# A change to a kernel

A Trainium2 kernel in Tile for eight cores. Each change is traced through the code before it is run; then its result is given, and at the end why.

## The inputs

From the reference program:

~~~python
kernel_name = 'mk_prb_d2_jaxref_r4_730af6'
~~~

The reference program's inputs, by name, type and shape, before any split over the cores:

~~~text
L0_attn_x: bfloat16 [1, 4096, 256]
L0_attn_W_q: bfloat16 [256, 256]
L0_attn_W_k: bfloat16 [256, 256]
L0_attn_W_v: bfloat16 [256, 256]
L0_attn_W_g: bfloat16 [256, 256]
L0_attn_W_o: bfloat16 [256, 256]
L0_attn_log_decay: bfloat16 [256]
L0_ffn_expert_sel: bfloat16 [16, 256]
L0_ffn_keys: bfloat16 [16, 256, 128]
L0_ffn_values: bfloat16 [16, 128, 256]
L1_attn_Wg: bfloat16 [4, 256, 256]
L1_attn_bg: bfloat16 [4, 256]
L1_attn_Wv: bfloat16 [4, 256, 256]
L1_attn_bv: bfloat16 [4, 256]
L1_attn_Wd: bfloat16 [4, 256, 256]
L1_attn_bd: bfloat16 [4, 256]
L1_attn_gate_W: bfloat16 [256, 4]
L1_ffn_gate_w: bfloat16 [8, 256]
L1_ffn_gate_b: bfloat16 [8]
L1_ffn_expert_bias: bfloat16 [8]
L1_ffn_w1: bfloat16 [8, 256, 1024]
L1_ffn_b1: bfloat16 [8, 1024]
L1_ffn_w2: bfloat16 [8, 1024, 256]
L1_ffn_b2: bfloat16 [8, 256]
~~~

## The kernel

This version passes the check below. Lines that stand in the diff are not repeated here, as marked.

~~~python
from contextlib import ExitStack
# ... lines 2 to 7 stand in the diff
I32 = mybir.dt.int32
A = mybir.AluOpType
ACT = mybir.ActivationFunctionType
AX = mybir.AxisListType
NT = 4
NB = 15
NS = NB * 64
GROUPS = [list(range(8))]
def input_shard_spec():
    return {"L0_attn_x": (None, ("core_a", "core_b", "hbm"), None)}
def kernel(tc, ins, outs):
    nc = tc.nc
    ins = {k: v[:] for k, v in ins.items()}
    out = outs[0]
    x_in = ins["L0_attn_x"]
    pid = nc.vector.partition_id()
    with ExitStack() as st:
        cp = st.enter_context(tc.sbuf_pool(name="const", bufs=1))
        wp = st.enter_context(tc.sbuf_pool(name="work", bufs=1))
        sp = st.enter_context(tc.sbuf_pool(name="stream", bufs=3))
        dp = st.enter_context(tc.tile_pool(name="dram", bufs=1, space=bass.MemoryType.DRAM))
        pm = st.enter_context(tc.psum_pool(name="pm", bufs=4))
        pa = st.enter_context(tc.psum_pool(name="pa", bufs=1))
        ps = st.enter_context(tc.psum_pool(name="ps", bufs=2))
        def sb(shape, dt, name, pool=wp, tag=None):
            return pool.tile(shape, dt, name=name, tag=tag or name)
        def mm(o, l, r, start, stop):
            return nc.tensor.matmul(o, l, r, start=start, stop=stop, skip_group_check=True)
        x = sb([128, NT, 256], BF, "x")
# ... lines 37 to 48 stand in the diff
        ld = sb([128, 1], BF, "ld", cp)
        nc.scalar.dma_start(out=ld[:], in_=ins["L0_attn_log_decay"][0:1].partition_broadcast(128))
        keys = sb([128, 16, 2, 128], BF, "keys", tag="T4a")
        for q in range(2):
# ... lines 53 to 106 stand in the diff
                self.xn = sb([128, NT, 256], BF, name + "xn")
                self.xT = sb([128, 2, 512], BF, name + "xT")
                self.mv = sb([128, NT, 2], F32, name + "mv")
                self.rs = sb([128, NT], F32, name + "rs")
            def stats(self, js):
                for j in js:
                    st6 = sp.tile([128, 6], F32, name="st6")
                    nc.vector.bn_stats(out=st6[:], in_=self.src[:, j])
                    nc.vector.bn_aggr(out=self.mv[:, j], in_=st6[:])
                s = slice(js[0], js[-1] + 1)
                nc.vector.tensor_scalar(out=self.rs[:, s], in0=self.mv[:, s, 1], scalar1=1e-5, scalar2=None, op0=A.add)
                nc.gpsimd.tensor_tensor(out=self.rs[:, s], in0=self.rs[:, s], in1=mhalf[:, s], op=A.pow)
            def norm(self, js, copy):
                for j in js:
                    nc.vector.tensor_scalar(out=self.xn[:, j], in0=self.src[:, j], scalar1=self.mv[:, j, 0:1], scalar2=self.rs[:, j:j + 1], op0=A.subtract, op1=A.mult)
                n = len(js)
                ptt = ps.tile([128, 2, n, 128], BF, name="pt")
                for i, j in enumerate(js):
                    for k in range(2):
                        nc.tensor.transpose(ptt[:, k, i], self.xn[:, j, k::2], ident[:])
                copy(out=self.xT[:, :, js[0] * 128:(js[-1] + 1) * 128], in_=ptt[:].rearrange("p k j t -> p k (j t)"))
        ln1 = LN(x, "a")
        for js in ((0, 1), (2, 3)):
            ln1.stats(js)
# ... lines 131 to 158 stand in the diff
            after_sel(nc.sync.dma_start(out=w1[:, e:e + 2], in_=ins["L1_ffn_w1"][e:e + 2].rearrange("e (p k) f -> p e k f", k=2)))
            after_sel(nc.sync.dma_start(out=w2[:, e:e + 2], in_=ins["L1_ffn_w2"][e:e + 2].rearrange("e (f p) d -> p e f d", p=128)))
        YT = sb([128, 2, 512], BF, "YT")
        gate = sb([128, 2, 512], BF, "gate")
        for o in range(2):
            p = pm.tile([128, 512], F32, name="mm")
            for k in range(2):
                mm(p[:], Msb[:, k, o::2], xT[:, k], start=(k == 0), stop=(k == 1))
            nc.scalar.copy(out=YT[:, o], in_=p[:])
        V = sb([128, NT, 256], BF, "V")
        for j2 in range(2):
            p = pm.tile([128, 2, 256], F32, name="mm")
            for j in range(2):
                for k in range(2):
                    jj = j2 * 2 + j
                    mm(p[:, j], xT[:, k, jj * 128:(jj + 1) * 128], wT["v"][:, k], start=(j == 0 and k == 0), stop=(j == 1 and k == 1))
            nc.vector.tensor_copy(out=V[:, j2 * 2:j2 * 2 + 2], in_=p[:])
        for o in range(2):
            p = pm.tile([128, 512], F32, name="mm")
            for k in range(2):
                mm(p[:], wT["g"][:, k, o * 128:(o + 1) * 128], xT[:, k], start=(k == 0), stop=(k == 1))
            nc.scalar.activation(out=gate[:, o], in_=p[:], func=ACT.Sigmoid)
        ST = sb([128, NT, 128], BF, "ST")
        p = pm.tile([128, NT, 128], F32, name="mm")
        for j in range(NT):
            for k in range(2):
                mm(p[:, j], xT[:, k, j * 128:(j + 1) * 128], YT[:, k, j * 128:(j + 1) * 128], start=(j == 0 and k == 0), stop=(j == NT - 1 and k == 1))
        nc.vector.tensor_tensor(out=ST[:], in0=p[:], in1=dmask[:].unsqueeze(1).broadcast_to([128, NT, 128]), op=A.mult)
        gO = sb([128, 2, 512], BF, "gO")
        for o in range(2):
            p = pm.tile([128, NT, 128], F32, name="mm")
            for j in range(NT):
# ... lines 191 to 230 stand in the diff
        ln2.norm((3,), nc.scalar.copy)
        xn2 = ln2.xn
        U = sb([128, 128], BF, "U", cp)
        nc.gpsimd.affine_select(out=U[:], in_=ones[:], pattern=[[1, 128]], compare_op=A.is_ge, fill=0.0, base=-1, channel_multiplier=-1)
        def iota(shape, dt, name, pattern, base, cm):
            t = sb(shape, dt, name, cp)
            nc.gpsimd.iota(t[:], pattern=pattern, base=base, channel_multiplier=cm, allow_small_or_imprecise_dtypes=True)
            return t
# ... lines 239 to 249 stand in the diff
            for k in range(2):
                mm(p[:, j, 0:8], xT2[:, k, j * 128:(j + 1) * 128], smT[:, k, 16:24], start=(j == 0 and k == 0), stop=False)
                mm(p[:, j, 8:12], xT2[:, k, j * 128:(j + 1) * 128], gW[:, k], start=False, stop=False)
            for i in range(2):
                mm(p[:, j, 0:8], ones[0:1, :], gb[:, i], start=False, stop=(j == NT - 1 and i == 1))
        nc.vector.tensor_copy(out=lg[:], in_=p[:])
        def top1(v, n, name):
            mx = sb([128, NT], F32, name + "mx")
            c = sb([128, NT, n], F32, name + "c")
            m2 = sb([128, NT], F32, name + "m2")
            hot = sb([128, NT, n], BF if n == 8 else F32, name + "h")
            def b(t):
                return t[:].unsqueeze(2).broadcast_to([128, NT, n])
            nc.vector.tensor_reduce(out=mx[:], in_=v, axis=AX.X, op=A.max)
            nc.vector.tensor_tensor(out=c[:], in0=v, in1=b(mx), op=A.is_equal)
            nc.vector.tensor_tensor(out=c[:], in0=c[:], in1=rev[:, 8 - n:8].unsqueeze(1).broadcast_to([128, NT, n]), op=A.mult)
            nc.vector.tensor_reduce(out=m2[:], in_=c[:], axis=AX.X, op=A.max)
            nc.vector.tensor_tensor(out=hot[:], in0=c[:], in1=b(m2), op=A.is_equal)
            return mx, hot
        _, oh = top1(lg[:, :, 0:8], 8, "oh")
        pr = pm.tile([128, NT + 1, 8], F32, name="mm")
        seq = []
        for j in range(NT):
            seq += [(j, ones, i) for i in range(j)] + [(j, U, j)]
        seq += [(NT, ones, i) for i in range(NT)]
        for n, (j, l, i) in enumerate(seq):
            mm(pr[:, j], l[:], oh[:, i], start=(n == 0), stop=(n == len(seq) - 1))
        rk = sb([128, NT + 1, 8], F32, "rk")
        nc.vector.tensor_copy(out=rk[:], in_=pr[:])
        ge = sb([128, 8, 7], F32, "ge")
        nc.vector.tensor_tensor(out=ge[:], in0=rk[:, NT].unsqueeze(2).broadcast_to([128, 8, 7]), in1=k64[:].unsqueeze(1).broadcast_to([128, 8, 7]), op=A.is_gt)
        ob = sb([128, 8], F32, "ob")
# ... lines 282 to 293 stand in the diff
        nc.vector.tensor_tensor(out=cst[:], in0=cst[:], in1=e64[:], op=A.subtract)
        def b8(t):
            return t[:].unsqueeze(1).broadcast_to([128, NT, 8])
        po = sb([128, NT, 8], F32, "po")
        nc.vector.scalar_tensor_tensor(out=po[:], in0=rk[:, 0:NT], scalar=64.0, in1=b8(cst), op0=A.is_ge, op1=A.mult)
        nc.vector.tensor_tensor(out=po[:], in0=po[:], in1=rk[:, 0:NT], op=A.add)
        nc.vector.tensor_tensor(out=po[:], in0=po[:], in1=b8(e64), op=A.add)
        nc.vector.tensor_tensor(out=po[:], in0=po[:], in1=oh[:], op=A.mult)
        pos = sb([128, NT], F32, "pos")
        nc.vector.tensor_reduce(out=pos[:], in_=po[:], axis=AX.X, op=A.add)
        pos16 = sb([128, NT], F16, "pos16")
        nc.vector.tensor_copy(out=pos16[:], in_=pos[:])
        P = []
        for j in range(NT):
# ... lines 308 to 327 stand in the diff
        nc.vector.scalar_tensor_tensor(out=g4b[:], in0=h1[:], scalar=-3e38, in1=g4, op0=A.mult, op1=A.add)
        t2, h2 = top1(g4b[:], 4, "g2")
        dlt = sb([128, NT], F32, "dlt")
        wA = sb([128, NT], F32, "wA")
        wB = sb([128, NT], F32, "wB")
        nc.vector.tensor_tensor(out=dlt[:], in0=t1[:], in1=t2[:], op=A.subtract)
        nc.scalar.activation(out=wA[:], in_=dlt[:], func=ACT.Sigmoid)
        nc.scalar.activation(out=wB[:], in_=dlt[:], func=ACT.Sigmoid, scale=-1.0)
        comb = sb([128, NT, 4], BF, "comb")
        nc.vector.tensor_tensor(out=h1[:], in0=h1[:], in1=wA[:].unsqueeze(2).broadcast_to([128, NT, 4]), op=A.mult)
        nc.vector.tensor_tensor(out=h2[:], in0=h2[:], in1=wB[:].unsqueeze(2).broadcast_to([128, NT, 4]), op=A.mult)
# ... lines 339 to 371 stand in the diff
            for k in range(2):
                p = pm.tile([128, 512], F32, name="mm")
                for j in range(NT):
                    mm(p[:, 0:hi - lo], xn2[:, j, k::2], P[j][:, lo:hi], start=(j == 0), stop=(j == NT - 1))
                (nc.scalar.copy if k else nc.vector.tensor_copy)(out=xg[k][:, lo:hi], in_=p[:, 0:hi - lo])
        ohT = sb([8, 512], BF, "ohT", tag="selT")
        pt = ps.tile([8, 512], BF, name="pt")
        for j in range(NT):
            nc.tensor.transpose(pt[:, j * 128:(j + 1) * 128], oh[:, j], ident[:])
        nc.vector.tensor_copy(out=ohT[:], in_=pt[:])
        pb = pm.tile([128, NT, 128], F32, name="mm")
        for j in range(NT):
            mm(pb[:, j], pos16[:, j:j + 1].broadcast_to([128, 128]), id16[:], start=(j == 0), stop=(j == NT - 1))
        posb = sb([128, 512], F16, "posb", tag="ST")
        nc.scalar.copy(out=posb[:], in_=pb[:].rearrange("p j t -> p (j t)"))
        PT = sb([128, 8, 512], BF, "PT", tag="T10")
        for s_ in range(8):
            nc.vector.tensor_scalar(out=PT[:, s_], in0=posb[:], scalar1=sidx[:, s_:s_ + 1], scalar2=None, op0=A.is_equal)
        combb = sb([128, 4, 512], BF, "combb", tag="r1")
        for m in range(4):
            p = pm.tile([128, NT, 128], F32, name="mm")
# ... lines 393 to 408 stand in the diff
            nc.scalar.activation(out=hT[:], in_=hb[:], func=ACT.Relu)
            return hT
        def down(s_, hts):
            py = ps.tile([128, 256], F32, name="pt")
            for f in range(8):
                for i, hT in enumerate(hts):
# ... lines 415 to 433 stand in the diff
            nc.vector.tensor_tensor(out=car[:, r + 1], in0=car[:, r], in1=rcv[:, r, 0:8], op=A.mult)
            nc.vector.tensor_tensor(out=car[:, r + 1], in0=car[:, r + 1], in1=rcv[:, r, 8:16], op=A.add)
        cin = sb([128, 8], F32, "cin")
        nc.vector.tensor_copy(out=cin[:], in_=car[:, bass.ds(pid, 1), :].rearrange("p a c -> p (a c)"))
        hw = sb([128, 8, 512], BF, "hw", tag="T11")
# ... lines 439 to 455 stand in the diff
~~~

## The check

Each version is built for the chip and then run in the instruction-level simulator with its race detector on. The run must end, and the outputs must be finite and agree with the reference within bounds. A version can fail by a data race, a semaphore race, a deadlock, NaN or inf, wrong values, a read of memory that it has not written, or a refusal by the build. The simulator fills memory that was never written with NaN and refuses most reads of bytes that still belong to an earlier tile. Tile gives a tile its slot at its first write; tiles of one tag take their slots in the order in which the code first writes them, while other ready work may be reordered; a deadlock over slots is found when the kernel is built.

## Change 1, to the kernel above

~~~diff
--- before.py
+++ after.py
@@ -2,6 +2,8 @@
 import concourse.bass as bass
 import concourse.tile as tile
 from concourse import mybir
+from concourse.libnrt import PhysicalAddress
+from concourse.replica_groups import get_dma_mask_from_physical, logical_to_physical_core_id
 BF = mybir.dt.bfloat16
 F32 = mybir.dt.float32
 F16 = mybir.dt.float16
@@ -37,12 +39,12 @@
         xr = x_in[0].rearrange("(j p) d -> p j d", p=128)
         nc.sync.dma_start(out=x[:, 0:2], in_=xr[:, 0:2])
         nc.scalar.dma_start(out=x[:, 2:4], in_=xr[:, 2:4])
+        W5 = sb([128, 5, 2, 256], BF, "W5", cp)
         w5 = {}
-        for n in ("g", "v", "q", "k", "o"):
-            t = sb([128, 2, 256], BF, "w_" + n, cp)
+        for i, n in enumerate(("q", "k", "g", "v", "o")):
             src = ins["L0_attn_W_" + n]
-            nc.sync.dma_start(out=t[:], in_=src.rearrange("(o p) d -> p o d", p=128) if n == "o" else src.rearrange("(p o) d -> p o d", o=2))
-            w5[n] = t
+            w5[n] = W5[:, i]
+            nc.sync.dma_start(out=w5[n], in_=src.rearrange("(o p) d -> p o d", p=128) if n == "o" else src.rearrange("(p o) d -> p o d", o=2))
         sm24 = sb([24, 256], BF, "sm24", cp)
         nc.scalar.dma_start(out=sm24[0:16, :], in_=ins["L0_ffn_expert_sel"])
         nc.scalar.dma_start(out=sm24[16:24, :], in_=ins["L1_ffn_gate_w"])
@@ -53,54 +55,14 @@
             nc.sync.dma_start(out=keys[:, q * 8:(q + 1) * 8], in_=ins["L0_ffn_keys"][q * 8:(q + 1) * 8].rearrange("e (p k) h -> p e k h", k=2))
         vals = sb([128, 16, 256], BF, "vals", tag="T4b")
         nc.sync.dma_start(out=vals[:], in_=ins["L0_ffn_values"].rearrange("e h v -> h e v"))
-        b24 = sb([24, 128], BF, "b24", cp)
-        for i, n in enumerate(("bg", "bv", "bd")):
-            nc.scalar.dma_start(out=b24[i * 8:(i + 1) * 8, :], in_=ins["L1_attn_" + n].rearrange("m (h p) -> (m h) p", p=128))
-        b1n = sb([64, 128], BF, "b1n", cp)
-        nc.scalar.dma_start(out=b1n[:], in_=ins["L1_ffn_b1"].rearrange("e (f p) -> (e f) p", p=128))
-        b2 = sb([8, 256], BF, "b2", cp)
-        nc.gpsimd.dma_start(out=b2[:], in_=ins["L1_ffn_b2"])
-        gW = sb([128, 2, 4], BF, "gW", cp)
-        nc.gpsimd.dma_start(out=gW[:], in_=ins["L1_attn_gate_W"].rearrange("(p k) m -> p k m", k=2))
-        gb = sb([1, 2, 8], BF, "gb", cp)
-        nc.gpsimd.dma_start(out=gb[:, 0], in_=ins["L1_ffn_gate_b"].unsqueeze(0))
-        nc.gpsimd.dma_start(out=gb[:, 1], in_=ins["L1_ffn_expert_bias"].unsqueeze(0))
         ones = sb([128, 128], BF, "ones", cp)
         nc.vector.memset(ones[:], 1.0)
+        mhalf = sb([128, NT], F32, "mhalf", cp)
+        nc.vector.memset(mhalf[:], -0.5)
+        warm = sb([128, 1], F32, "warm", cp)
+        nc.scalar.activation(out=warm[:], in_=mhalf[:, 0:1], func=ACT.Sigmoid)
         ident = sb([128, 128], BF, "ident", cp)
         nc.gpsimd.affine_select(out=ident[:], in_=ones[:], pattern=[[1, 128]], compare_op=A.is_equal, fill=0.0, base=0, channel_multiplier=-1)
-        m01 = sb([128, 128], BF, "m01", cp)
-        nc.gpsimd.affine_select(out=m01[:], in_=ones[:], pattern=[[1, 128]], compare_op=A.is_ge, fill=0.0, base=0, channel_multiplier=-1)
-        nc.gpsimd.affine_select(out=m01[:], in_=m01[:], pattern=[[-32, 4], [0, 32]], compare_op=A.is_ge, fill=0.0, base=0, channel_multiplier=1)
-        mhalf = sb([128, NT], F32, "mhalf", cp)
-        nc.vector.memset(mhalf[:], -0.5)
-        dec = sb([128, 1], F32, "dec", cp)
-        nc.scalar.activation(out=dec[:], in_=ld[:], func=ACT.Sigmoid)
-        dmask = sb([128, 128], F32, "dmask", cp)
-        dstep = sb([128, 128], F32, "dstep", cp)
-        nc.vector.tensor_scalar(out=dstep[:], in0=m01[:], scalar1=dec[:], scalar2=None, op0=A.mult)
-        nc.vector.tensor_tensor_scan(out=dmask[:], data0=dstep[:], data1=ident[:], initial=0.0, op0=A.mult, op1=A.add)
-        wT = {}
-        for n in ("g", "v", "o"):
-            t = sb([128, 2, 256], BF, "wT_" + n, cp)
-            pt = ps.tile([128, 2, 256], BF, name="pt")
-            for o in range(2):
-                for k in range(2):
-                    nc.tensor.transpose(pt[:, k, o * 128:(o + 1) * 128], w5[n][:, o, k::2], ident[:])
-            nc.scalar.copy(out=t[:], in_=pt[:])
-            wT[n] = t
-        smT = sb([128, 2, 24], BF, "smT", cp)
-        pt = ps.tile([128, 2, 24], BF, name="pt")
-        for k in range(2):
-            nc.tensor.transpose(pt[:, k], sm24[:, k::2], ident[0:24, 0:24])
-        nc.scalar.copy(out=smT[:], in_=pt[:])
-        bT = sb([128, 88], F32, "bT", cp)
-        Msb = sb([128, 2, 256], BF, "Msb", cp)
-        pM = pm.tile([128, 2, 256], F32, name="mm")
-        for d1 in range(2):
-            for o in range(2):
-                mm(pM[:, d1], w5["q"][:, o, d1::2], w5["k"][:, o], start=(d1 == 0 and o == 0), stop=(d1 == 1 and o == 1))
-        nc.scalar.copy(out=Msb[:], in_=pM[:])
         class LN:
             def __init__(self, src, name):
                 self.src = src
@@ -131,28 +93,72 @@
         ln1.norm((0, 1), nc.scalar.copy)
         ln1.norm((2, 3), nc.vector.tensor_copy)
         xT = ln1.xT
+        smT = sb([128, 2, 24], BF, "smT", cp)
+        pt = ps.tile([128, 2, 24], BF, name="pt")
+        for k in range(2):
+            nc.tensor.transpose(pt[:, k], sm24[:, k::2], ident[0:24, 0:24])
+        nc.scalar.copy(out=smT[:], in_=pt[:])
+        Msb = sb([128, 2, 256], BF, "Msb", cp)
+        pM = pm.tile([128, 2, 256], F32, name="mm")
+        for d1 in range(2):
+            for o in range(2):
+                mm(pM[:, d1], w5["q"][:, o, d1::2], w5["k"][:, o], start=(d1 == 0 and o == 0), stop=(d1 == 1 and o == 1))
+        nc.scalar.copy(out=Msb[:], in_=pM[:])
+        wT = {}
+        for n in ("v", "g", "o"):
+            t = sb([128, 2, 256], BF, "wT_" + n, cp)
+            pt = ps.tile([128, 2, 256], BF, name="pt")
+            for o in range(2):
+                for k in range(2):
+                    nc.tensor.transpose(pt[:, k, o * 128:(o + 1) * 128], w5[n][:, o, k::2], ident[:])
+            nc.scalar.copy(out=t[:], in_=pt[:])
+            wT[n] = t
+        m01 = sb([128, 128], BF, "m01", cp)
+        nc.gpsimd.affine_select(out=m01[:], in_=ones[:], pattern=[[1, 128]], compare_op=A.is_ge, fill=0.0, base=0, channel_multiplier=-1)
+        nc.gpsimd.affine_select(out=m01[:], in_=m01[:], pattern=[[-32, 4], [0, 32]], compare_op=A.is_ge, fill=0.0, base=0, channel_multiplier=1)
+        dec = sb([128, 1], F32, "dec", cp)
+        nc.scalar.activation(out=dec[:], in_=ld[:], func=ACT.Sigmoid)
+        dmask = sb([128, 128], F32, "dmask", cp)
+        dstep = sb([128, 128], F32, "dstep", cp)
+        nc.vector.tensor_scalar(out=dstep[:], in0=m01[:], scalar1=dec[:], scalar2=None, op0=A.mult)
+        nc.vector.tensor_tensor_scan(out=dmask[:], data0=dstep[:], data1=ident[:], initial=0.0, op0=A.mult, op1=A.add)
         r1 = sb([128, NT, 256], F32, "r1")
         for j in range(NT):
             nc.gpsimd.tensor_scalar(out=r1[:, j], in0=x[:, j], scalar1=ln1.mv[:, j, 0:1], scalar2=ln1.rs[:, j:j + 1], op0=A.subtract, op1=A.mult)
             nc.gpsimd.tensor_tensor(out=r1[:, j], in0=r1[:, j], in1=x[:, j], op=A.add)
+        b24 = sb([24, 128], BF, "b24", cp)
+        for i, n in enumerate(("bg", "bv", "bd")):
+            nc.gpsimd.dma_start(out=b24[i * 8:(i + 1) * 8, :], in_=ins["L1_attn_" + n].rearrange("m (h p) -> (m h) p", p=128))
+        b1n = sb([64, 128], BF, "b1n", cp)
+        nc.gpsimd.dma_start(out=b1n[:], in_=ins["L1_ffn_b1"].rearrange("e (f p) -> (e f) p", p=128))
+        b2 = sb([8, 256], BF, "b2", cp)
+        nc.gpsimd.dma_start(out=b2[:], in_=ins["L1_ffn_b2"])
+        gW = sb([128, 2, 4], BF, "gW", cp)
+        nc.gpsimd.dma_start(out=gW[:], in_=ins["L1_attn_gate_W"].rearrange("(p k) m -> p k m", k=2))
+        gb = sb([1, 2, 8], BF, "gb", cp)
+        nc.gpsimd.dma_start(out=gb[:, 0], in_=ins["L1_ffn_gate_b"].unsqueeze(0))
+        nc.gpsimd.dma_start(out=gb[:, 1], in_=ins["L1_ffn_expert_bias"].unsqueeze(0))
+        bT = sb([128, 88], F32, "bT", cp)
         selT = sb([16, 512], BF, "selT")
         p = pm.tile([128, 512], F32, name="mm")
         for k in range(2):
             mm(p[0:16, :], smT[:, k, 0:16], xT[:, k], start=(k == 0), stop=(k == 1))
         nc.scalar.activation(out=selT[:], in_=p[0:16, :], func=ACT.Sigmoid)
-        sel_d = dp.tile([16, 512], BF, name="sel_d")
-        nc.sync.dma_start(out=sel_d[:], in_=selT[:])
-        selb = [sb([128, 8, 512], BF, f"selb{i}", tag=f"T1{i}") for i in range(2)]
-        for q in range(4):
-            last_sel = nc.sync.dma_start(out=selb[q // 2][:, q % 2 * 4:q % 2 * 4 + 4], in_=sel_d[q * 4:(q + 1) * 4, :].flatten().partition_broadcast(128))
-        def after_sel(d):
-            tc.add_manual_dep(d.ins, last_sel.ins.name, mybir.DependencyInfo(mybir.DependencyClass.NoSync, mybir.DependencyReason.DATA), reason="queue order")
         wa = {}
         for n in ("Wg", "Wv", "Wd"):
             wa[n] = sb([128, 4, 2, 256], BF, "a" + n, cp)
-        for m2 in range(2):
-            for n in ("Wg", "Wv", "Wd"):
-                after_sel(nc.sync.dma_start(out=wa[n][:, m2 * 2:m2 * 2 + 2], in_=ins["L1_attn_" + n][m2 * 2:m2 * 2 + 2].rearrange("m (p k) e -> p m k e", k=2)))
+        def load_wa(m2):
+            return [nc.sync.dma_start(out=wa[n][:, m2 * 2:m2 * 2 + 2], in_=ins["L1_attn_" + n][m2 * 2:m2 * 2 + 2].rearrange("m (p k) e -> p m k e", k=2)) for n in ("Wg", "Wv", "Wd")]
+        load_wa(0)
+        selb = [sb([128, 8, 512], BF, f"selb{i}", tag=f"T1{i}") for i in range(2)]
+        sel_d = dp.tile([8, 512], BF, name="sel_d")
+        nc.sync.dma_start(out=sel_d[:], in_=selT[8:16, :])
+        for q in range(2):
+            last_sel = nc.sync.dma_start(out=selb[1][:, q * 4:q * 4 + 4], in_=sel_d[q * 4:(q + 1) * 4, :].flatten().partition_broadcast(128))
+        def after_sel(d):
+            tc.add_manual_dep(d.ins, last_sel.ins.name, mybir.DependencyInfo(mybir.DependencyClass.NoSync, mybir.DependencyReason.DATA), reason="queue order")
+        for d in load_wa(1):
+            after_sel(d)
         w1 = sb([128, 8, 2, 1024], BF, "w1", cp)
         w2 = sb([128, 8, 8, 256], BF, "w2", cp)
         for e in range(0, 8, 2):
@@ -191,40 +197,52 @@
                 mm(p[:, j], V[:, j, o * 128:(o + 1) * 128], ST[:, j], start=(j == 0), stop=(j == NT - 1))
             nc.vector.tensor_tensor(out=gO[:, o], in0=p[:].rearrange("p j t -> p (j t)"), in1=gate[:, o], op=A.mult)
         acc = [pa.tile([128, 2, 256], F32, name=f"acc{i}") for i in range(2)]
+        for e in range(8):
+            p = pm.tile([128, 512], F32, name="mm")
+            mm(p[:], ident[0:16, e:e + 1].broadcast_to([16, 128]), selT[:], start=True, stop=True)
+            nc.scalar.copy(out=selb[0][:, e], in_=p[:])
         scT = sb([128, 16, 512], BF, "scT", tag="T2")
-        for e in range(16):
-            p = pm.tile([128, 512], F32, name="mm")
-            for k in range(2):
-                mm(p[:], keys[:, e, k], xT[:, k], start=(k == 0), stop=(k == 1))
-            nc.vector.scalar_tensor_tensor(out=scT[:, e], in0=p[:], scalar=0.0, in1=selb[e // 8][:, e % 8], op0=A.max, op1=A.mult)
-            if e == 7:
-                for j in range(NT):
-                    for o in range(2):
-                        mm(acc[j // 2][:, j % 2], gO[:, o, j * 128:(j + 1) * 128], wT["o"][:, o], start=(j % 2 == 0 and o == 0), stop=False)
-                pt = ps.tile([128, 88], BF, name="pt")
-                nc.tensor.transpose(pt[:, 0:24], b24[:], ident[0:24, 0:24])
-                nc.tensor.transpose(pt[:, 24:88], b1n[:], ident[0:64, 0:64])
-                nc.scalar.copy(out=bT[:], in_=pt[:])
         x1 = sb([128, NT, 256], F32, "x1")
         ln2 = LN(x1, "b")
         xT2 = ln2.xT
-        def val(j, e):
-            mm(acc[j // 2][:, j % 2], scT[:, e, j * 128:(j + 1) * 128], vals[:, e], start=False, stop=(e == 15))
+        def scores(hf):
+            ts = slice(hf * 256, hf * 256 + 256)
+            for e2 in range(8):
+                p = pm.tile([128, 2, 256], F32, name="mm")
+                for i in range(2):
+                    for k in range(2):
+                        mm(p[:, i], keys[:, e2 * 2 + i, k], xT[:, k, ts], start=(i == 0 and k == 0), stop=(i == 1 and k == 1))
+                o = scT[:, e2 * 2:e2 * 2 + 2, ts]
+                sl = selb[e2 // 4][:, e2 % 4 * 2:e2 % 4 * 2 + 2, ts]
+                if e2 % 2:
+                    t = sp.tile([128, 2, 256], BF, name="hb")
+                    nc.scalar.activation(out=t[:], in_=p[:], func=ACT.Relu)
+                    nc.vector.tensor_tensor(out=o, in0=t[:], in1=sl, op=A.mult)
+                else:
+                    nc.vector.scalar_tensor_tensor(out=o, in0=p[:], scalar=0.0, in1=sl, op0=A.max, op1=A.mult)
+        def val(j):
+            for o in range(2):
+                mm(acc[j // 2][:, j % 2], gO[:, o, j * 128:(j + 1) * 128], wT["o"][:, o], start=(j % 2 == 0 and o == 0), stop=False)
+            for e in range(16):
+                mm(acc[j // 2][:, j % 2], scT[:, e, j * 128:(j + 1) * 128], vals[:, e], start=False, stop=(e == 15))
         def resid(j):
             nc.vector.tensor_tensor(out=x1[:, j], in0=acc[j // 2][:, j % 2], in1=r1[:, j], op=A.add)
-        for e in range(16):
-            for j in range(2):
-                val(j, e)
-        for j in range(2):
-            resid(j)
+        scores(0)
+        val(0)
+        val(1)
+        scores(1)
+        pt = ps.tile([128, 88], BF, name="pt")
+        nc.tensor.transpose(pt[:, 0:24], b24[:], ident[0:24, 0:24])
+        nc.tensor.transpose(pt[:, 24:88], b1n[:], ident[0:64, 0:64])
+        nc.scalar.copy(out=bT[:], in_=pt[:])
+        resid(0)
+        resid(1)
         ln2.stats((0, 1))
-        for e in range(16):
-            val(2, e)
+        val(2)
         ln2.norm((0, 1), nc.scalar.copy)
         resid(2)
         ln2.stats((2,))
-        for e in range(16):
-            val(3, e)
+        val(3)
         ln2.norm((2,), nc.scalar.copy)
         resid(3)
         ln2.stats((3,))
@@ -239,11 +257,19 @@
         iot = iota([128, NS], F16, "iot", [[1, NS]], 0, 0)
         k64 = iota([128, 7], F32, "k64", [[64, 7]], 64, 0)
         e64 = iota([128, 8], F32, "e64", [[64, 8]], 0, 0)
-        sidx = iota([128, 8], F32, "sidx", [[128, 8]], 0, 1)
-        bidx = iota([128, 7], F32, "bidx", [[1, 7]], 0, 0)
+        sidx = iota([128, 8], F32, "sidx", [[64, 8]], 0, 1)
+        nc.gpsimd.tensor_scalar(out=sidx[64:128], in0=sidx[64:128], scalar1=448.0, scalar2=None, op0=A.add)
+        bidx = iota([128, 8], F32, "bidx", [[1, 8]], 0, 0)
         rev = iota([128, 8], F32, "rev", [[-1, 8]], 8, 0)
         id16 = sb([128, 128], F16, "id16", cp)
         nc.gpsimd.tensor_copy(out=id16[:], in_=ident[:])
+        f8 = sb([64, 8], F32, "f8", cp)
+        nc.vector.tensor_reduce(out=f8[:], in_=ident[0:64, 0:64].rearrange("p (e f) -> p f e", e=8), axis=AX.X, op=A.add)
+        e8 = sb([64, 8], F32, "e8", cp)
+        nc.vector.tensor_reduce(out=e8[:], in_=ident[0:64, 0:64].rearrange("p (e f) -> p e f", e=8), axis=AX.X, op=A.add)
+        nc.vector.tensor_tensor(out=e8[:], in0=e8[:], in1=bidx[0:64], op=A.mult)
+        pdv = sb([64, 1], F32, "pdv", cp)
+        nc.vector.tensor_reduce(out=pdv[:], in_=e8[:], axis=AX.X, op=A.add)
         lg = sb([128, NT, 12], F32, "lg")
         p = pm.tile([128, NT, 12], F32, name="mm")
         for j in range(NT):
@@ -282,12 +308,12 @@
         nc.vector.tensor_reduce(out=ob[:], in_=ge[:], axis=AX.X, op=A.add)
         oi = sb([128, 8], F32, "oi")
         nc.vector.tensor_tensor_scan(out=oi[:], data0=ob[:], data1=ob[:], initial=0.0, op0=A.add, op1=A.bypass)
-        le = sb([1, 7, 8], F32, "le")
-        nc.vector.tensor_tensor(out=le[:], in0=oi[0:1].unsqueeze(1).broadcast_to([1, 7, 8]), in1=bidx[0:1].unsqueeze(2).broadcast_to([1, 7, 8]), op=A.is_le)
-        ef = sb([1, 7], F32, "ef")
+        le = sb([64, 7, 8], F32, "le")
+        nc.vector.tensor_tensor(out=le[:], in0=oi[0:64].unsqueeze(1).broadcast_to([64, 7, 8]), in1=bidx[0:64, 0:7].unsqueeze(2).broadcast_to([64, 7, 8]), op=A.is_le)
+        ef = sb([64, 7], F32, "ef")
         nc.vector.tensor_reduce(out=ef[:], in_=le[:], axis=AX.X, op=A.add)
         eidx = sb([1, 7], I32, "eidx")
-        nc.vector.tensor_scalar(out=eidx[:], in0=ef[:], scalar1=7.0, scalar2=None, op0=A.min)
+        nc.vector.tensor_scalar(out=eidx[:], in0=ef[0:1], scalar1=7.0, scalar2=None, op0=A.min)
         cst = sb([128, 8], F32, "cst")
         nc.vector.tensor_tensor(out=cst[:], in0=oi[:], in1=ob[:], op=A.subtract)
         nc.vector.tensor_scalar(out=cst[:], in0=cst[:], scalar1=64.0, scalar2=448.0, op0=A.mult, op1=A.add)
@@ -308,20 +334,26 @@
             t = sb([128, NS], BF, f"P{j}", tag=("YT", "gate", "V", "gO")[j])
             nc.vector.tensor_scalar(out=t[:], in0=iot[:], scalar1=pos[:, j:j + 1], scalar2=None, op0=A.is_equal)
             P.append(t)
-        bT2 = sb([128, 64], F32, "bT2", cp)
-        nc.gpsimd.tensor_copy(out=bT2[:], in_=bT[:, 24:88])
-        W = [(w1[:, e], w2[:, e], bT2[:, e * 8:e * 8 + 8]) for e in range(8)]
+        eh = sb([64, 7], F32, "eh")
+        nc.vector.tensor_scalar(out=eh[:], in0=ef[:], scalar1=pdv[:], scalar2=None, op0=A.is_equal)
+        bsel = sb([64, 7, 8], BF, "bsel")
+        nc.vector.tensor_tensor(out=bsel[:], in0=eh[:].unsqueeze(2).broadcast_to([64, 7, 8]), in1=f8[:].unsqueeze(1).broadcast_to([64, 7, 8]), op=A.mult)
+        pbs = pm.tile([128, 7, 8], F32, name="mm")
+        mm(pbs[:], b1n[:], bsel[:], start=True, stop=True)
+        ovb = sb([128, 7, 8], F32, "ovb")
+        nc.vector.tensor_copy(out=ovb[:], in_=pbs[:])
+        W = [None] * NB
+        for e in range(8):
+            W[2 * e] = (w1[:, e], w2[:, e], bT[:, 24 + e * 8:32 + e * 8], e * 64)
         stags = ["T4a", "T4b", "S0"]
         for b in range(7):
             rv = nc.sync.value_load(eidx[0:1, b:b + 1], min_val=0, max_val=7)
             sg = sb([128, 4096], BF, f"sg{b}", tag=stags[b % 3])
-            sb_ = sb([128, 8], F32, f"sgb{b}")
             a1 = sg[:, 0:2048].rearrange("p (k f) -> p k f", k=2)
             a2 = sg[:, 2048:4096].rearrange("p (f d) -> p f d", f=8)
-            nc.sync.dma_start(out=sb_[:], in_=bT2[:, bass.ds(rv * 8, 8)])
             nc.sync.dma_start(out=a1, in_=ins["L1_ffn_w1"][bass.ds(rv, 1)].rearrange("o (p k) f -> p (o k) f", k=2))
             nc.sync.dma_start(out=a2, in_=ins["L1_ffn_w2"][bass.ds(rv, 1)].rearrange("o (f p) d -> p (o f) d", p=128))
-            W.append((a1, a2, sb_[:]))
+            W[2 * b + 1] = (a1, a2, ovb[:, b], 512 + b * 64)
         g4 = lg[:, :, 8:12]
         t1, h1 = top1(g4, 4, "g1")
         g4b = sb([128, NT, 4], F32, "g4b")
@@ -339,33 +371,48 @@
         nc.vector.tensor_tensor(out=comb[:], in0=h1[:], in1=h2[:], op=A.add)
         hA = sb([128, 2, 8, 512], BF, "hA", tag="T2")
         hs, Ac = hA[:, 0], hA[:, 1]
-        for c in range(8):
+        SRC = (("Wg", ACT.Sigmoid), ("Wv", ACT.Tanh), ("Wd", ACT.Sigmoid))
+        Z = [None] * 8
+        def proj(c, lo, hi):
             m, h = c // 2, c % 2
-            z = {}
-            halves = ((0, 256), (256, 512)) if c == 0 else ((0, 512),)
-            pz = {n: pm.tile([128, 512], F32, name="mm") for n in ("Wg", "Wv", "Wd")}
-            for lo, hi in halves:
-                for n in ("Wg", "Wv", "Wd"):
-                    for k in range(2):
-                        mm(pz[n][:, lo:hi], wa[n][:, m, k, h * 128:(h + 1) * 128], xT2[:, k, lo:hi], start=(k == 0 and lo == 0), stop=(k == 1 and hi == 512))
-            for i, (n, f) in enumerate((("Wg", ACT.Sigmoid), ("Wv", ACT.Tanh), ("Wd", ACT.Sigmoid))):
-                t = sp.tile([128, 512], F32 if n == "Wd" else BF, name="z" + n)
-                nc.scalar.activation(out=t[:], in_=pz[n][:], func=f, bias=bT[:, i * 8 + c:i * 8 + c + 1])
-                z[n] = t
-            xs = sp.tile([128, 512], BF, name="xs")
-            nc.vector.tensor_tensor(out=xs[:], in0=z["Wg"][:], in1=z["Wv"][:], op=A.mult)
-            a = z["Wd"]
-            nc.gpsimd.tensor_scalar(out=a[:], in0=z["Wd"][:], scalar1=0.998, scalar2=0.001, op0=A.mult, op1=A.add)
+            if Z[c] is None:
+                Z[c] = [sp.tile([128, 512], F32 if n == "Wd" else BF, name="z" + n) for n, _ in SRC] + [sp.tile([128, 512], BF, name="xs")]
+            n_ = hi - lo
+            if n_ == 512:
+                pz = [pm.tile([128, 512], F32, name="mm")[:] for _ in SRC]
+            else:
+                pgv = pm.tile([128, 2, 256], F32, name="mm")
+                pd = pm.tile([128, 256], F32, name="mm")
+                pz = [pgv[:, 0], pgv[:, 1], pd[:]]
+            for i, (n, f) in enumerate(SRC):
+                packed = n_ < 512 and i < 2
+                for k in range(2):
+                    mm(pz[i], wa[n][:, m, k, h * 128:(h + 1) * 128], xT2[:, k, lo:hi], start=(k == 0 and not (packed and i == 1)), stop=(k == 1 and not (packed and i == 0)))
+            for i, (n, f) in enumerate(SRC):
+                nc.scalar.activation(out=Z[c][i][:, lo:hi], in_=pz[i], func=f, bias=bT[:, i * 8 + c:i * 8 + c + 1])
+            zg, zv, a, xs = (t[:, lo:hi] for t in Z[c])
+            nc.vector.tensor_tensor(out=xs, in0=zg, in1=zv, op=A.mult)
+            nc.gpsimd.tensor_scalar(out=a, in0=a, scalar1=0.998, scalar2=0.001, op0=A.mult, op1=A.add)
+        def scan(c):
+            a, xs = Z[c][2], Z[c][3]
             nc.vector.tensor_tensor_scan(out=hs[:, c], data0=a[:], data1=xs[:], initial=0.0, op0=A.mult, op1=A.add)
             nc.vector.tensor_tensor_scan(out=Ac[:, c], data0=a[:], data1=a[:], initial=1.0, op0=A.mult, op1=A.bypass)
+        for c in range(3):
+            proj(c, 0, 256)
+        for c in range(3):
+            proj(c, 256, 512)
+            scan(c)
+        for c in range(3, 8):
+            proj(c, 0, 512)
+            scan(c)
         snd = sb([128, 16], F32, "snd")
         rcv = sb([128, 8, 16], F32, "rcv")
         nc.vector.tensor_copy(out=snd[:, 0:8], in_=Ac[:, :, 511])
         nc.vector.tensor_copy(out=snd[:, 8:16], in_=hs[:, :, 511])
-        with tc.collective(replica_groups=GROUPS, shared_outs=[rcv[:]], sems=1) as cc:
-            (rs_,) = cc.sems
-            cc.remote_dma_broadcast_einops(rcv[:], snd[:], remote_sem=rs_, repeat="R p f -> S p R f")
-            cc.wait_inc(rs_, 16, acquire=[rcv[:]])
+        ev = [sb([128, 8, 256], BF, f"ev{j}", cp, tag=("aWg", "aWv", "aWd", "W5")[j]) for j in range(NT)]
+        cc = st.enter_context(tc.collective(replica_groups=GROUPS, shared_outs=[rcv[:]] + [t[:] for t in ev], sems=1 + NT))
+        cc.remote_dma_broadcast_einops(rcv[:], snd[:], remote_sem=cc.sems[0], repeat="R p f -> S p R f")
+        cc.wait_inc(cc.sems[0], 16, acquire=[rcv[:]])
         acc2 = [pa.tile([128, 2, 256], F32, name=f"acc{i}") for i in range(2)]
         xg = [sb([128, NS], BF, f"xg{k}", tag=("x", "axT")[k]) for k in range(2)]
         for lo, hi in ((0, 512), (512, NS)):
@@ -393,16 +440,14 @@
             for j in range(NT):
                 mm(p[:, j], comb[:, j, m:m + 1].broadcast_to([128, 128]), ident[:], start=(j == 0), stop=(j == NT - 1))
             nc.scalar.copy(out=combb[:, m], in_=p[:].rearrange("p j t -> p (j t)"))
-        for j in range(NT):
-            mm(acc2[j // 2][:, j % 2], ohT[:, j * 128:(j + 1) * 128], b2[:], start=(j % 2 == 0), stop=False)
         y = sb([128, 8, 256], BF, "y")
         nc.gpsimd.memset(y[64:128, 7], 0.0)
         def up(b):
-            a1, a2, bias = W[b]
+            a1, a2, bias, lo = W[b]
             ph = pm.tile([128, 8, 64], F32, name="mm")
             for f in range(8):
                 for k in range(2):
-                    mm(ph[:, f], a1[:, k, f * 128:(f + 1) * 128], xg[k][:, b * 64:(b + 1) * 64], start=(f == 0 and k == 0), stop=(f == 7 and k == 1))
+                    mm(ph[:, f], a1[:, k, f * 128:(f + 1) * 128], xg[k][:, lo:lo + 64], start=(f == 0 and k == 0), stop=(f == 7 and k == 1))
             hb = sp.tile([128, 8, 64], BF, name="hb")
             nc.vector.tensor_tensor(out=hb[:], in0=ph[:], in1=bias.unsqueeze(2).broadcast_to([128, 8, 64]), op=A.add)
             hT = sp.tile([128, 8, 64], BF, name="hT")
@@ -415,19 +460,13 @@
                     mm(py[i * 64:(i + 1) * 64], hT[:, f], W[s_ * 2 + i][1][:, f], start=(f == 0), stop=(f == 7))
             n = 64 * len(hts)
             (nc.vector.tensor_copy if s_ % 2 else nc.scalar.copy)(out=y[0:n, s_], in_=py[0:n])
-        def scatter(s_, js, stop):
-            for j in js:
-                mm(acc2[j // 2][:, j % 2], PT[:, s_, j * 128:(j + 1) * 128], y[:, s_], start=False, stop=stop and j % 2 == 1)
         prev = None
         for s_ in range(8):
             hts = [up(b) for b in range(s_ * 2, min(NB, s_ * 2 + 2))]
             if prev is not None:
                 down(s_ - 1, prev)
-            if s_ >= 2:
-                scatter(s_ - 2, range(NT), False)
             prev = hts
         down(7, prev)
-        scatter(6, range(NT), False)
         car = sb([128, 9, 8], F32, "car")
         nc.vector.memset(car[:, 0], 0.0)
         for r in range(7):
@@ -439,17 +478,28 @@
         for c in range(8):
             nc.vector.scalar_tensor_tensor(out=hw[:, c], in0=Ac[:, c], scalar=cin[:, c:c + 1], in1=hs[:, c], op0=A.mult, op1=A.add)
             nc.vector.tensor_tensor(out=hw[:, c], in0=hw[:, c], in1=combb[:, c // 2], op=A.mult)
-        for c in range(8):
-            for j in range(NT):
+        for j in range(NT):
+            ts = slice(j * 128, (j + 1) * 128)
+            o = acc2[j // 2][:, j % 2]
+            mm(o, ohT[:, ts], b2[:], start=(j % 2 == 0), stop=False)
+            for c in range(8):
                 h = c % 2
-                mm(acc2[j // 2][:, j % 2, h * 128:(h + 1) * 128], hw[:, c, j * 128:(j + 1) * 128], ident[:], start=False, stop=False)
-        scatter(7, range(NT), True)
-        mine = sb([128, NT, 256], BF, "mine", tag="axn")
-        for j in range(NT):
-            nc.vector.tensor_tensor(out=mine[:, j], in0=acc2[j // 2][:, j % 2], in1=x1[:, j], op=A.add)
-        every = sb([128, 8, NT * 256], BF, "every", tag="T2")
-        with tc.collective(replica_groups=GROUPS, shared_outs=[every[:]], sems=1) as cc:
-            (rs_,) = cc.sems
-            cc.remote_dma_broadcast_einops(every[:], mine[:].rearrange("p j d -> p (j d)"), remote_sem=rs_, repeat="R p f -> S p R f")
-            cc.wait_inc(rs_, 16, acquire=[every[:]])
-        nc.sync.dma_start(out=out[0].rearrange("(r j p) d -> p r j d", r=8, p=128), in_=every[:].rearrange("p r (j d) -> p r j d", j=NT))
+                mm(o[:, h * 128:(h + 1) * 128], hw[:, c, ts], ident[:], start=False, stop=False)
+            for s_ in range(8):
+                mm(o, PT[:, s_, ts], y[:, s_], start=False, stop=(s_ == 7 and j % 2 == 1))
+            nc.vector.tensor_tensor(out=ev[j][:, 0], in0=o, in1=x1[:, j], op=A.add)
+        for arm in tc.SwitchCoreId([mybir.EngineType.Pool]):
+            r = arm.logical % 8
+            first = arm.logical - r
+            phys = [logical_to_physical_core_id(first + q, arm.node_id_4) for q in range(8)]
+            masks = [get_dma_mask_from_physical(ph, phys[0]) for ph in phys]
+            if r:
+                pa_ = PhysicalAddress.from_phys(phys[0], node_id=arm.node_id_4)
+                for j in range(NT):
+                    cc.remote_dma(ev[j][:, r], ev[j][:, 0], remote_sem=cc.sems[1 + j], pid=pa_.pnc, routing_id=pa_.rid, dma_engine_mask=masks[r])
+            else:
+                for j in range(NT):
+                    cc.wait_inc(cc.sems[1 + j], sum(m.bit_count() for m in masks[1:]), acquire=[ev[j][:]])
+        outr = out[0].rearrange("(r j p) d -> j p r d", r=8, p=128)
+        for j in range(NT):
+            nc.sync.dma_start(out=outr[j], in_=ev[j][:])
~~~

### Trace

1. Hunks in order.
   - Imports: `PhysicalAddress`, `get_dma_mask_from_physical`, `logical_to_physical_core_id`.
   - Five weight tiles become slices of `W5` [128,5,2,256].
   - The small loads b24, b1n, b2, gW and gb, and the mask, transpose and Msb work, move after LN1. A `warm` Sigmoid is added.
   - `sel_d` shrinks to 8 rows. `selb[0]` is now built by matmul and the first of `wa`'s two parts is loaded ahead of `sel_d` in the code.
   - Scores run in two token halves of 256, and `val(j)` includes the W_o matmuls.
   - `sidx` is re-based, `bidx` widened to 8, and `f8`, `e8`, `pdv` added. `le` and `ef` go to 64 partitions.
   - Overflow biases come from a matmul into `ovb`, and the blocks of `W` are interleaved.
   - The projection is split into `proj` and `scan` with `Z`.
   - `ev[0..3]` take tags aWg, aWv, aWd and W5. One collective stays open with five semaphores.
   - Final accumulation goes per j. `every` and the second broadcast go, replaced by a per-core `SwitchCoreId` and four output DMAs.

2. Moved reads: who writes the bytes first? `ident` and `mhalf` are made before `class LN`. `ones` precedes `ident`, and `ld` is loaded above. `smT` is made before the `selT` matmul. `Msb`, `wT["v"]`, `wT["g"]` and `dmask` all precede YT, V, gate and ST. `b24` and `b1n` are loaded before the transposes into `bT`, and `bT` is filled before the first `proj` uses it as a bias. No name is read ahead of its writer.

3. `selb[0]`: does the matmul give the right rows? The lhsT `ident[0:16, e:e+1].broadcast_to([16, 128])` is 1 only at k=e, so out[p,t] = selT[e,t] on all 128 partitions. e=0 gives row 0 and e=7 gives row 7. Rows 8 to 15 go through `sel_d`: q=0 writes `selb[1][:, 0:4]` and q=1 writes 4:8. In `scores`, e2=0 uses `selb[0][:, 0:2]`, e2=3 uses `selb[0][:, 6:8]` and e2=7 uses `selb[1][:, 6:8]`. All indices match.

4. PSUM flags in `scores` and `val`. A `p` tile is 2·256·4 = 2048 B, one bank. First_mm is set only at i=0,k=0, so the columns of i=1 find clear bits and overwrite. In `val`, j=0 sets first_mm on acc[0], and j=1 enters with start=False on clear columns. For acc[1], `resid(2)` reads columns 0:256 before val(3) writes 256:512. Tile orders accesses to the same bank, so the two engines do not overlap. pm 4 + pa 2 + ps 2 = 8 banks.

5. Projection slots. With `bufs=3`, c=0,1,2 hold all three slots of zWg, zWv, zWd and xs in the first halves. The second half of c=0 is followed by `scan(0)`, the last reader of zWd and xs. c=3 therefore waits only on c=0, which is written earlier in code, so there is no slot cycle. In packed mode `pgv` has first_mm only at i=0, and `pd` has its own bank.

6. Block order against slots. W[2e] carries lo=64e and W[2b+1] carries lo=512+64b. `down(s_)` puts i=0 on partitions 0–63 and i=1 on 64–127 of `y[:, s_]`. `sidx` gives 64s+p below 64, and 64s+p+448 above, so p=64 and s=0 gives 512. At s=6, p=127 the value is 384+127+448 = 959, which is NS−1. At s=7 only W[14] runs, and `y[64:128, 7]` is zeroed. Token positions use 448 + 64·start with rank at least 64, giving 512 upwards. These agree.

7. Overflow bias. `f8[p,f]` is 1 where p mod 8 = f, and `pdv` = p // 8. `b1n` rows are e·8+f, so `mm(pbs[:], b1n[:], bsel[:])` picks b1 of expert ef. With ef=8, an unused block, `eh` is all zero and the bias is 0; no token has a position in such a block. All shapes are 64-partition and start at partition 0.

8. Reuse of wa's memory by `ev`. Each `ev[j]` is 8·256·2 = 4096 B. wa is 4·2·256·2 = 4096 B and W5 is 5120 B, so they fit. The last wa read is proj(7), and W5's are the transposes and pM, all ahead of the collective in the code.

9. Final group per j. For j=0, first_mm falls on the b2 matmul, and columns 256:512 are overwritten first at j=1. The vector add reads the first half before the bank's stop at j=1. Bit 2 has no effect on hardware, and a synchronised mid-group read is allowed by the Trainium skill's PSUM page. Wrong sums do not follow.

10. Who fills `ev[j]`, core by core? The local writer is `tensor_tensor(out=ev[j][:, 0], ...)`, index 0 only, on every core. For r≠0 the arm runs `cc.remote_dma(ev[j][:, r], ev[j][:, 0], ..., pid=pa_.pnc, ...)` with `pa_` from `phys[0]`, so every send targets the first core. On r=0, slots 1 to 7 arrive from r=1..7, and the wait sums the seven mask bit counts before acquiring `ev[j][:]`. Core 0 is complete: slot 0 local, slots 1 to 7 remote.

11. The same question for core 3. It writes `ev[0][:, 0]` and sends it to slot 3 of core 0. Nothing is sent to core 3, because every target is `phys[0]`. Its arm has no `wait_inc` and no acquire. Slots 1 to 7 of its `ev[0]` therefore have no writer.

12. Does core 3 read those slots? The loop `nc.sync.dma_start(out=outr[j], in_=ev[j][:])` stands outside the `SwitchCoreId` arms, so every core runs it over all eight slots. On cores 1 to 7 it reads 7·256 elements per partition per j that this tile never received. The bytes were last written as wa or W5 data and belong to the earlier tile of the tag. The removed code broadcast to all eight cores and acquired `every[:]` everywhere, so this exposure is new. Whether `shared_outs` itself re-marks those bytes is not printed; no printed line puts data there. If the read were let through, the outputs of cores 1 to 7 would hold weights or NaN in those slots, harmless only if core 0's output alone is judged.

13. Remaining: semaphore sharing. Each `cc.sems[1 + j]` serves one j, so increments for different j do not mix. On core 0 the wait needs every increment of that j.

14. Weighing. Scores, routing, bias and accumulation trace clean. The one place with a missing writer is the output DMA on cores 1 to 7, reading `ev[j][:, 1:8]`. It would be met on every schedule. The forecast is a refused read of memory not written or still holding another tile's data, with a real chance of passing if the collective claims the tiles and only the first core's output is compared.

Verdict before the run: it reads memory that it has not written, or goes out of bounds (chance of passing: 45 in 100).

### Result

The version read memory that it had not written, or went out of bounds.

~~~text
concourse.bass_interp.WorkerFailure: Worker process crashed during simulation: 2 (exit code 1), 3 (exit code 1), 4 (exit code 1), 5 (exit code 1), 6 (exit code 1), 7 (exit code 1), 8 (exit code 1)
Worker 2 raised RuntimeError: Attempt to read data for sbuf tensor ev0_1022 (id: 160) accessed memory that's potentially conflicting with
- aWg_249 (line 35, id: 41)
(The other workers' errors are in this exception's `raised`, and on stderr.)
~~~

## Trying a fix

Steps 11 and 12 found this: workers 2 to 8 are cores 1 to 7, `ev0_1022` is `ev[0]`, and `aWg_249` is its tag's earlier tile. Every core needs all eight slots; a separate source keeps incoming slot 0 from overwriting `ev[j][:, 0]` during its send.

~~~diff
--- before.py
+++ after.py
@@ -479,4 +479,5 @@
             nc.vector.scalar_tensor_tensor(out=hw[:, c], in0=Ac[:, c], scalar=cin[:, c:c + 1], in1=hs[:, c], op0=A.mult, op1=A.add)
             nc.vector.tensor_tensor(out=hw[:, c], in0=hw[:, c], in1=combb[:, c // 2], op=A.mult)
+        mine = sb([128, NT, 256], BF, "mine", tag="axn")
         for j in range(NT):
             ts = slice(j * 128, (j + 1) * 128)
@@ -488,17 +489,7 @@
             for s_ in range(8):
                 mm(o, PT[:, s_, ts], y[:, s_], start=False, stop=(s_ == 7 and j % 2 == 1))
-            nc.vector.tensor_tensor(out=ev[j][:, 0], in0=o, in1=x1[:, j], op=A.add)
-        for arm in tc.SwitchCoreId([mybir.EngineType.Pool]):
-            r = arm.logical % 8
-            first = arm.logical - r
-            phys = [logical_to_physical_core_id(first + q, arm.node_id_4) for q in range(8)]
-            masks = [get_dma_mask_from_physical(ph, phys[0]) for ph in phys]
-            if r:
-                pa_ = PhysicalAddress.from_phys(phys[0], node_id=arm.node_id_4)
-                for j in range(NT):
-                    cc.remote_dma(ev[j][:, r], ev[j][:, 0], remote_sem=cc.sems[1 + j], pid=pa_.pnc, routing_id=pa_.rid, dma_engine_mask=masks[r])
-            else:
-                for j in range(NT):
-                    cc.wait_inc(cc.sems[1 + j], sum(m.bit_count() for m in masks[1:]), acquire=[ev[j][:]])
+            nc.vector.tensor_tensor(out=mine[:, j], in0=o, in1=x1[:, j], op=A.add)
+            cc.remote_dma_broadcast_einops(ev[j][:], mine[:, j], remote_sem=cc.sems[1 + j], repeat="R p f -> S p R f")
+            cc.wait_inc(cc.sems[1 + j], 16, acquire=[ev[j][:]])
         outr = out[0].rearrange("(r j p) d -> j p r d", r=8, p=128)
         for j in range(NT):
~~~

Each core now receives eight slots per `ev[j]`: eight senders add 2 each, giving 16 on that tile's own semaphore, and the output DMA waits for it. `mine` takes 2048 bytes under the existing `axn` tag, whose last printed readers are LN1's transposes. The call has the form already used for `rcv`. The remaining risk is five broadcasts within one open collective, or a later fault in the interleaved blocks that the refused read hid. Chance of passing: 77 in 100.

The patched version passed the check.

The run confirms that four per-`j` broadcasts fill every `ev` slot before the output reads; it does not show the patched version on a chip, where it was not run. The patch cures the fault and gives up the change's gather on the first core, with its `SwitchCoreId` arms. "Every core needs all eight slots" holds only while every core issues the output DMAs; confining them to the first core is another place to mend.

## Why change 1 failed

The rule that decides the case is the checker's: most reads of bytes that still belong to an earlier tile are refused, this output DMA's among them, whatever the values are later used for. Opening the collective with the `ev` tiles in `shared_outs` did not lift it for slots that no core wrote.

Before the change, `cc.remote_dma_broadcast_einops(every[:], ...)` filled all eight slots on all eight cores, and `acquire=[every[:]]` held each core's output DMA until the count of 16 had come.

On a chip (not run) nothing refuses such a read; the seven cores would store old weight bytes in their `out`. The patched version stores received slots there. Whether `out` is separate per core is not printed, so harm to the judged result is unclear.

The trace in hindsight. The forecast was right, by the right cause; steps 10 to 12 decided it and hold. Step 9 misnames a flag: the Trainium skill's PSUM page gives the stop flag as bit 1, value 0x2, not bit 2. Step 7's "All shapes are 64-partition" is too wide, since `pbs` and `ovb` have 128 partitions. The verdict rests on neither.

Step 12 left open whether `shared_outs` re-marks the bytes. The message settles that, since the read was refused. The alternative in step 14, a pass if only the first core's output is judged, fell too, because the refusal comes at the read. The missing wait on core 3 in step 11 is not the fault by itself: no count could fill slots that no core sends. The patched version supplies both the senders and the wait.

To carry over. When a broadcast to all cores becomes sends to one core, list for each core which slots of the receiving tile get a writer, and check that every later read of the whole tile runs only on a core where each slot has a writer, local or remote, and waits for those writes.
